# Deeper pipelining of the ScalarE work in the final combine stage: four diagonal buffers and normalisation two trips behind

A Trainium2 kernel in raw Bass, reviewed for correctness before it was run.

## The reference

~~~python
import numpy as np
import jax
import jax.numpy as jnp
def _softmax(x, axis=-1):
    return jax.nn.softmax(x, axis=axis)
def _gelu(x):
    return jax.nn.gelu(x, approximate=True)
def _silu(x):
    return jax.nn.silu(x)
def _sigmoid(x):
    return jax.nn.sigmoid(x)
def _layernorm(x, axis=-1, eps=1e-05):
    m = jnp.mean(x, axis=axis, keepdims=True)
    v = jnp.var(x, axis=axis, keepdims=True)
    return (x - m) / jnp.sqrt(v + eps)
def _scatter_add(tgt, idx, src, axis=0):
    return tgt.at[idx].add(src)
def _segment_sum(src, seg, n):
    return jax.ops.segment_sum(src, seg, n)
kernel_name = 'mk_xattn_seq_d1_seqx_r4_6f484b'
def setup_inputs(seed: int=0):
    np.random.seed(seed)
    _w = jnp.asarray
    def _rec_inputs():
        import jax
        import jax.numpy as jnp
        _rk = jax.random.key(seed)
        x = -0.0002928 + 1 * jax.random.normal(jax.random.fold_in(_rk, 1), (16, 256, 256), jnp.float32)
        _lenS = 256 - jax.random.randint(jax.random.fold_in(_rk, 7), (16,), 0, max(1, 256 // 4) + 1, jnp.int32)
        _lenS2 = 256 - jax.random.randint(jax.random.fold_in(_rk, 8), (16,), 0, max(1, 256 // 4) + 1, jnp.int32)
        _ctx_1024P = jax.random.normal(jax.random.fold_in(_rk, 11), (16, 16, 256), jnp.float32)
        _ctx_1024c = jax.random.dirichlet(jax.random.fold_in(_rk, 511), 0.3 * jnp.ones((16,), jnp.float32), (16, 256))
        _ctx_1024t = jnp.einsum('bsk,bkd->bsd', _ctx_1024c, _ctx_1024P)
        _ctx_1024t = _ctx_1024t * jax.lax.rsqrt(jnp.mean(jnp.square(_ctx_1024t)) + 1e-12) * 0.953939
        ctx_1024 = -1.39393e-06 + 0.999914 * (_ctx_1024t + 0.3 * jax.random.normal(jax.random.fold_in(_rk, 611), (16, 256, 256), jnp.float32))
        return (x, ctx_1024)
    x, ctx_1024 = _rec_inputs()
    def _L0_xattn_setup():
        import jax, jax.numpy as jnp
        import numpy as np
        B, S, SE, D, H, FF, E, K = (2, 512, 512, 256, 16, 1024, 8, 2)
        HD = D // H
        def _layernorm(x, g, b):
            m = x.mean(-1, keepdims=True)
            v = ((x - m) ** 2).mean(-1, keepdims=True)
            return (x - m) / jnp.sqrt(v + 1e-05) * g + b
        def _attn(q_in, k_in, v_in, wq, bq, wk, bk, wv, bv, wo, bo, causal):
            Bq, Sq, Dm = q_in.shape
            Sk = k_in.shape[1]
            Q = (q_in @ wq + bq).reshape(Bq, Sq, H, HD)
            Kp = (k_in @ wk + bk).reshape(Bq, Sk, H, HD)
            V = (v_in @ wv + bv).reshape(Bq, Sk, H, HD)
            scores = jnp.einsum('bqhd,bkhd->bhqk', Q, Kp) / jnp.sqrt(jnp.float32(HD))
            if causal:
                mask = jnp.tril(jnp.ones((Sq, Sk), bool))
                scores = jnp.where(mask, scores, -jnp.inf)
            a = jax.nn.softmax(scores, axis=-1)
            o = jnp.einsum('bhqk,bkhd->bqhd', a, V).reshape(Bq, Sq, Dm)
            return o @ wo + bo
        def _moe(x, rw, rb, w1, b1, w2, b2):
            T = x.shape[0] * x.shape[1]
            xf = x.reshape(T, D)
            router_weights = jax.nn.softmax(xf @ rw + rb, axis=-1)
            topw, topi = jax.lax.top_k(router_weights, K)
            topw = jax.nn.softmax(topw, axis=-1)
            combine = jnp.zeros((T, E), xf.dtype).at[jnp.arange(T)[:, None], topi].add(topw)
            h = jax.nn.gelu(jnp.einsum('td,edf->etf', xf, w1) + b1[:, None, :], approximate=False)
            eo = jnp.einsum('etf,efd->etd', h, w2) + b2[:, None, :]
            out = jnp.einsum('etd,te->td', eo, combine)
            return out.reshape(x.shape)
        key = jax.random.key(seed)
        ks = jax.random.split(key, 32)
        w = lambda k, shape: jax.random.normal(k, shape, jnp.float32) * 0.02
        inp = {'x': jax.random.normal(ks[0], (B, S, D), jnp.float32), 'encoder_output': jax.random.normal(ks[1], (B, SE, D), jnp.float32), 'sa_wq': w(ks[2], (D, D)), 'sa_bq': jnp.zeros((D,), jnp.float32), 'sa_wk': w(ks[3], (D, D)), 'sa_bk': jnp.zeros((D,), jnp.float32), 'sa_wv': w(ks[4], (D, D)), 'sa_bv': jnp.zeros((D,), jnp.float32), 'sa_wo': w(ks[5], (D, D)), 'sa_bo': jnp.zeros((D,), jnp.float32), 'ca_wq': w(ks[6], (D, D)), 'ca_bq': jnp.zeros((D,), jnp.float32), 'ca_wk': w(ks[7], (D, D)), 'ca_bk': jnp.zeros((D,), jnp.float32), 'ca_wv': w(ks[8], (D, D)), 'ca_bv': jnp.zeros((D,), jnp.float32), 'ca_wo': w(ks[9], (D, D)), 'ca_bo': jnp.zeros((D,), jnp.float32), 'ln1_g': jnp.ones((D,), jnp.float32), 'ln1_b': jnp.zeros((D,), jnp.float32), 'ln2_g': jnp.ones((D,), jnp.float32), 'ln2_b': jnp.zeros((D,), jnp.float32), 'ln3_g': jnp.ones((D,), jnp.float32), 'ln3_b': jnp.zeros((D,), jnp.float32), 'router_w': w(ks[10], (D, E)), 'router_b': jnp.zeros((E,), jnp.float32), 'e_w1': w(ks[11], (E, D, FF)), 'e_b1': jnp.zeros((E, FF), jnp.float32), 'e_w2': w(ks[12], (E, FF, D)), 'e_b2': jnp.zeros((E, D), jnp.float32)}
        return inp
    _L0_xattn_all = _L0_xattn_setup()
    _L0_xattn_in = {k: v for k, v in _L0_xattn_all.items() if k in ('sa_wq', 'sa_bq', 'sa_wk', 'sa_bk', 'sa_wv', 'sa_bv', 'sa_wo', 'sa_bo', 'ca_wq', 'ca_bq', 'ca_wk', 'ca_bk', 'ca_wv', 'ca_bv', 'ca_wo', 'ca_bo', 'ln1_g', 'ln1_b', 'ln2_g', 'ln2_b', 'ln3_g', 'ln3_b', 'router_w', 'router_b', 'e_w1', 'e_b1', 'e_w2', 'e_b2')}
    del _L0_xattn_all
    return {'x': x, 'ctx_1024': ctx_1024, 'L0_xattn_sa_wq': _L0_xattn_in['sa_wq'], 'L0_xattn_sa_bq': _L0_xattn_in['sa_bq'], 'L0_xattn_sa_wk': _L0_xattn_in['sa_wk'], 'L0_xattn_sa_bk': _L0_xattn_in['sa_bk'], 'L0_xattn_sa_wv': _L0_xattn_in['sa_wv'], 'L0_xattn_sa_bv': _L0_xattn_in['sa_bv'], 'L0_xattn_sa_wo': _L0_xattn_in['sa_wo'], 'L0_xattn_sa_bo': _L0_xattn_in['sa_bo'], 'L0_xattn_ca_wq': _L0_xattn_in['ca_wq'], 'L0_xattn_ca_bq': _L0_xattn_in['ca_bq'], 'L0_xattn_ca_wk': _L0_xattn_in['ca_wk'], 'L0_xattn_ca_bk': _L0_xattn_in['ca_bk'], 'L0_xattn_ca_wv': _L0_xattn_in['ca_wv'], 'L0_xattn_ca_bv': _L0_xattn_in['ca_bv'], 'L0_xattn_ca_wo': _L0_xattn_in['ca_wo'], 'L0_xattn_ca_bo': _L0_xattn_in['ca_bo'], 'L0_xattn_ln1_g': _L0_xattn_in['ln1_g'], 'L0_xattn_ln1_b': _L0_xattn_in['ln1_b'], 'L0_xattn_ln2_g': _L0_xattn_in['ln2_g'], 'L0_xattn_ln2_b': _L0_xattn_in['ln2_b'], 'L0_xattn_ln3_g': _L0_xattn_in['ln3_g'], 'L0_xattn_ln3_b': _L0_xattn_in['ln3_b'], 'L0_xattn_router_w': _L0_xattn_in['router_w'], 'L0_xattn_router_b': _L0_xattn_in['router_b'], 'L0_xattn_e_w1': _L0_xattn_in['e_w1'], 'L0_xattn_e_b1': _L0_xattn_in['e_b1'], 'L0_xattn_e_w2': _L0_xattn_in['e_w2'], 'L0_xattn_e_b2': _L0_xattn_in['e_b2']}
def reference(x, ctx_1024, L0_xattn_sa_wq, L0_xattn_sa_bq, L0_xattn_sa_wk, L0_xattn_sa_bk, L0_xattn_sa_wv, L0_xattn_sa_bv, L0_xattn_sa_wo, L0_xattn_sa_bo, L0_xattn_ca_wq, L0_xattn_ca_bq, L0_xattn_ca_wk, L0_xattn_ca_bk, L0_xattn_ca_wv, L0_xattn_ca_bv, L0_xattn_ca_wo, L0_xattn_ca_bo, L0_xattn_ln1_g, L0_xattn_ln1_b, L0_xattn_ln2_g, L0_xattn_ln2_b, L0_xattn_ln3_g, L0_xattn_ln3_b, L0_xattn_router_w, L0_xattn_router_b, L0_xattn_e_w1, L0_xattn_e_b1, L0_xattn_e_w2, L0_xattn_e_b2):
    import jax
    import jax.numpy as jnp
    def _L0_xattn_ref(x, encoder_output, sa_wq, sa_bq, sa_wk, sa_bk, sa_wv, sa_bv, sa_wo, sa_bo, ca_wq, ca_bq, ca_wk, ca_bk, ca_wv, ca_bv, ca_wo, ca_bo, ln1_g, ln1_b, ln2_g, ln2_b, ln3_g, ln3_b, router_w, router_b, e_w1, e_b1, e_w2, e_b2):
        import jax, jax.numpy as jnp
        import numpy as np
        B, S, SE, D, H, FF, E, K = (2, 512, 512, 256, 16, 1024, 8, 2)
        HD = D // H
        def _layernorm(x, g, b):
            m = x.mean(-1, keepdims=True)
            v = ((x - m) ** 2).mean(-1, keepdims=True)
            return (x - m) / jnp.sqrt(v + 1e-05) * g + b
        def _attn(q_in, k_in, v_in, wq, bq, wk, bk, wv, bv, wo, bo, causal):
            Bq, Sq, Dm = q_in.shape
            Sk = k_in.shape[1]
            Q = (q_in @ wq + bq).reshape(Bq, Sq, H, HD)
            Kp = (k_in @ wk + bk).reshape(Bq, Sk, H, HD)
            V = (v_in @ wv + bv).reshape(Bq, Sk, H, HD)
            scores = jnp.einsum('bqhd,bkhd->bhqk', Q, Kp) / jnp.sqrt(jnp.float32(HD))
            if causal:
                mask = jnp.tril(jnp.ones((Sq, Sk), bool))
                scores = jnp.where(mask, scores, -jnp.inf)
            a = jax.nn.softmax(scores, axis=-1)
            o = jnp.einsum('bhqk,bkhd->bqhd', a, V).reshape(Bq, Sq, Dm)
            return o @ wo + bo
        def _moe(x, rw, rb, w1, b1, w2, b2):
            T = x.shape[0] * x.shape[1]
            xf = x.reshape(T, D)
            router_weights = jax.nn.softmax(xf @ rw + rb, axis=-1)
            topw, topi = jax.lax.top_k(router_weights, K)
            topw = jax.nn.softmax(topw, axis=-1)
            combine = jnp.zeros((T, E), xf.dtype).at[jnp.arange(T)[:, None], topi].add(topw)
            h = jax.nn.gelu(jnp.einsum('td,edf->etf', xf, w1) + b1[:, None, :], approximate=False)
            eo = jnp.einsum('etf,efd->etd', h, w2) + b2[:, None, :]
            out = jnp.einsum('etd,te->td', eo, combine)
            return out.reshape(x.shape)
        x = _layernorm(x + _attn(x, x, x, sa_wq, sa_bq, sa_wk, sa_bk, sa_wv, sa_bv, sa_wo, sa_bo, True), ln1_g, ln1_b)
        x = _layernorm(x + _attn(x, encoder_output, encoder_output, ca_wq, ca_bq, ca_wk, ca_bk, ca_wv, ca_bv, ca_wo, ca_bo, False), ln2_g, ln2_b)
        x = _layernorm(x + _moe(x, router_w, router_b, e_w1, e_b1, e_w2, e_b2), ln3_g, ln3_b)
        return x
    x = _L0_xattn_ref(x, ctx_1024, L0_xattn_sa_wq, L0_xattn_sa_bq, L0_xattn_sa_wk, L0_xattn_sa_bk, L0_xattn_sa_wv, L0_xattn_sa_bv, L0_xattn_sa_wo, L0_xattn_sa_bo, L0_xattn_ca_wq, L0_xattn_ca_bq, L0_xattn_ca_wk, L0_xattn_ca_bk, L0_xattn_ca_wv, L0_xattn_ca_bv, L0_xattn_ca_wo, L0_xattn_ca_bo, L0_xattn_ln1_g, L0_xattn_ln1_b, L0_xattn_ln2_g, L0_xattn_ln2_b, L0_xattn_ln3_g, L0_xattn_ln3_b, L0_xattn_router_w, L0_xattn_router_b, L0_xattn_e_w1, L0_xattn_e_b1, L0_xattn_e_w2, L0_xattn_e_b2)
    return x
_drawn_inputs = setup_inputs
def setup_inputs(seed=0):
    import zlib
    import numpy as np
    out = dict(_drawn_inputs(seed))
    spreads = {'L0_xattn_sa_bq': (0.0, 0.8),
     'L0_xattn_sa_bk': (0.0, 0.8),
     'L0_xattn_sa_bv': (0.0, 0.1),
     'L0_xattn_sa_bo': (0.0, 0.1),
     'L0_xattn_ca_bq': (0.0, 0.8),
     'L0_xattn_ca_bk': (0.0, 0.8),
     'L0_xattn_ca_bv': (0.0, 0.1),
     'L0_xattn_ca_bo': (0.0, 0.1),
     'L0_xattn_ln1_g': (1.0, 0.2),
     'L0_xattn_ln1_b': (0.0, 0.1),
     'L0_xattn_ln2_g': (1.0, 0.2),
     'L0_xattn_ln2_b': (0.0, 0.1),
     'L0_xattn_ln3_g': (1.0, 0.2),
     'L0_xattn_ln3_b': (0.0, 0.1),
     'L0_xattn_router_b': (0.0, 0.1),
     'L0_xattn_e_b1': (0.0, 0.341),
     'L0_xattn_e_b2': (0.0, 0.1)}
    factors = {'L0_xattn_sa_wq': 8.0,
     'L0_xattn_sa_wk': 8.0,
     'L0_xattn_sa_wv': 3.009,
     'L0_xattn_ca_wq': 8.0,
     'L0_xattn_ca_wk': 8.0}
    for name, (base, spread) in spreads.items():
        noise = np.random.default_rng([zlib.crc32(name.encode()), seed]).standard_normal(out[name].shape)
        drawn = base * np.exp(spread * noise) if base else spread * noise
        out[name] = jnp.asarray(drawn.astype(out[name].dtype))
    for name, factor in factors.items():
        out[name] = (out[name] * factor).astype(out[name].dtype)
    return out
~~~

## The kernel before

This version passed the check below.

Parts that the change does not touch are left out, as marked.

~~~python
import concourse.bass as bass
from concourse import mybir
from contextlib import ExitStack
F32 = mybir.dt.float32
F32R = mybir.dt.float32r
BF16 = mybir.dt.bfloat16
I32 = mybir.dt.int32
ALU = mybir.AluOpType
ACT = mybir.ActivationFunctionType
AX = mybir.AxisListType
P = 128
B, S, D, H = 16, 256, 256, 16
HD = D // H
ST = S // P
DC = D // P
HC = P // HD
G = 4
GH = H // G
VW = 32
ITEMS = 2 * B
PARTS = 3
MROW = P - 1
SCALE = float(HD) ** -0.5
MASKED = -1.0e30
EPS = 1e-5
E, FF, K = 8, 1024, 2
T = B * S
NT = T // P
BLK = 256
BT = BLK // P
FJ = FF // P
NBLK = (T * K + E * (BLK - 1)) // BLK
LOGB = BLK.bit_length() - 1
NH = NBLK * BT
LAG = 2
WCOLS = DC * FF + FJ * D
# ... lines 37 to 79 left out
def attention_program(nc, x, ctxt, sa, ca, ln1, ln2, router, tables, out):
    stack = ExitStack()
    with stack:
        def sb(name, shape, dt=F32):
            return stack.enter_context(nc.sbuf_tensor(name, shape, dt))
        def sem(name):
            return stack.enter_context(nc.semaphore(name))
        def two(make, name, *a):
            return [make(f"{name}{k}", *a) for k in range(2)]
        x1 = nc.dram_tensor("x1_scratch", (B, P, ST, D), F32, kind="Internal").ap()
        bounce = nc.dram_tensor("qk_bounce", (2, 2, 2, HD, HC * DC * S), F32, kind="Internal").ap()
# ... lines 91 to 97 left out
        rb_sb = sb("rb_sb", [E, 1])
        ident = tables.ident
        ident_bf = sb("ident_bf", [P, P], BF16)
        mask_qk = sb("mask_qk", [P, ST, P], BF16)
# ... lines 102 to 142 left out
        def bank(name):
            return stack.enter_context(nc.psum_tensor(name, [P, 512], F32))
# ... lines 145 to 270 left out
        def _(eng):
            g = nc.gpsimd
            g.memset(ident[:, :], 0.0).then_inc(pool_chain, 1)
            g.memset(mask_qk[:, :, :], 0.0).then_inc(pool_chain, 1)
            g.memset(eps[:, :], EPS).then_inc(const_made, 1)
            g.memset(minus_half[:, :], -0.5).then_inc(const_made, 1)
            g.memset(minus_one[:, :], -1.0).then_inc(const_made, 1)
            eng.wait_ge(pool_chain, 2)
            g.affine_select(out=ident[:, :], in_=ident[:, :], compare_op=ALU.not_equal, fill=1.0, base=0,
                            pattern=[[-1, P]], channel_multiplier=1).then_inc(pool_chain, 1)
            g.affine_select(out=mask_qk[:, :, :], in_=mask_qk[:, :, :], compare_op=ALU.is_ge, fill=MASKED, base=0,
                            pattern=[[0, ST], [-1, P]], channel_multiplier=1).then_inc(const_made, 1)
            eng.wait_ge(pool_chain, 3)
            g.tensor_copy(ident_bf[:, :], ident[:, :]).then_inc(const_made, 1)
            g.memset(ones_row[:, :], 1.0).then_inc(ones_made, 1)
            g.memset(q_stack[0][:, :, :].bitcast(F32), 0.0).then_inc(zeroed[0], 1)
# ... lines 287 to 289 left out
            def cycle(c):
# ... lines 291 to 294 left out
                def masked(group):
                    if now.exists() and not now.cross:
                        eng.wait_ge(act_exp, c.count(H, 0, GH * (group + 1)))
                        g.tensor_tensor(mask_carrier[:, :], eps[:, :], minus_half[:, :], ALU.add)
                        diagonal = probs[group % 2][:, :, :, 0:P].rearrange("p h t q -> p (h t) q")
                        g.affine_select(out=diagonal, in_=diagonal, compare_op=ALU.is_ge, fill=0.0, base=0,
                                        pattern=[[0, GH * ST], [1, P]], channel_multiplier=-1).then_inc(pool_masked, 1)
                if done.exists():
# ... lines 303 to 334 left out
        def _(eng):
# ... lines 336 to 348 left out
            def cycle(c):
# ... lines 350 to 365 left out
                def project(q, bk, ready, done):
# ... lines 367 to 371 left out
                    for i in range(DC):
                        last = a.activation(proj_hi[q][:, i, :], misc[bk][:, i * S:(i + 1) * S], ACT.Identity,
                                            bias=qk_bias[w + q][:, i:i + 1])
                    last.then_inc(done, 1)
                for h in range(H):
# ... lines 377 to 392 left out
                    if h == 2 and done.exists():
                        eng.wait_ge(pool_shift, c.count(1, -2, 1))
                        for t in range(ST):
                            last = a.activation(z[j][:, t, :], y[j][:, t, :], ACT.Identity, scale=rstd[j][:, t:t + 1],
                                                bias=shift[j][:, t:t + 1])
                        last.then_inc(act_z, 1)
# ... lines 399 to 417 left out
                    if h == 10 and done.exists() and done.cross:
                        eng.wait_ge(pe_lt, c.count(1, -2 - B, 1))
                        a.activation(logits_t[:, :], misc[0][0:E, 0:S], ACT.Identity, bias=rb_sb[:, 0:1]).then_inc(act_lt, 1)
                    if h == 11 and now.exists():
                        from_values(0, 1)
# ... lines 423 to 432 left out
        def _(eng):
# ... lines 434 to 449 left out
            def cycle(c):
# ... lines 451 to 455 left out
                def divide(n, pair):
                    eng.wait_ge(pe_tr, c.count(2, n, pair + 1))
                    got = misc[0][:, :].rearrange("p (k w) -> p k w", w=VW)
                    v.reciprocal(inv_sum[:, :], got[:, :, HD]).then_inc(dve_inv, 1)
                    eng.wait_ge(dve_inv, c.count(2, n, pair + 1))
                    wait(eng, pe_ot, c.count(1, n, 0))
                    for t in range(ST):
                        last = v.tensor_tensor(
                            heads[:, t, pair * P:(pair + 1) * P].rearrange("p (k d) -> p k d", d=HD),
                            got[:, 8 * t:8 * t + 8, 0:HD],
                            inv_sum[:, 8 * t:8 * t + 8].unsqueeze(2).to_broadcast([P, 8, HD]), ALU.mult)
                    last.then_inc(dve_tr, 1)
# ... lines 468 to 557 left out
        def _(eng):
            pe = nc.tensor
            eng.wait_ge(const_made, 5)
            def split_product(dst, left_hi, left_lo, right_hi, right_lo):
                for i in range(DC):
                    for n, (l, r) in enumerate(((left_hi, right_hi), (left_hi, right_lo), (left_lo, right_hi))):
                        last = pe.matmul(dst, l(i), r(i), start=(i == 0 and n == 0), stop=(i == DC - 1 and n == 2))
                return last
            def cycle(c):
# ... lines 567 to 569 left out
                def values(n, g):
# ... lines 571 to 579 left out
                    for t in range(ST):
                        q0 = P * t if not it.cross else 0
                        for hh in range(GH):
                            last = pe.matmul(av_bank[VW * hh:VW * hh + VW, q0:S], v_aug[k][:, t, GH * g + hh, :],
                                             probs[g % 2][:, hh, t, 0:S - q0] if t else probs[g % 2][:, hh, t, :],
                                             start=(t == 0), stop=(t == ST - 1), tile_position=(0, VW * hh))
                    last.then_inc(pe_av, 1)
                def max_rows(n, half, free, count):
# ... lines 588 to 592 left out
                    for t in range(ST):
                        last = pe.transpose(misc[0][0:H // 2, t * P:(t + 1) * P],
                                            maxima[it.parity][:, t, half * H // 2:(half + 1) * H // 2], ident[:, :])
                    last.then_inc(pe_mt, 1)
                def head_rows(n, pair, count):
# ... lines 598 to 600 left out
                    for t in range(ST):
                        for gi in range(2):
                            last = pe.transpose(misc[0][:, (2 * t + gi) * P:(2 * t + gi + 1) * P],
                                                heads_t[2 * pair + gi][:, t * P:(t + 1) * P], ident[:, :])
                    last.then_inc(pe_tr, 1)
                for h in range(H):
                    if smax.exists():
# ... lines 608 to 611 left out
                        if smax.cross:
                            for t in range(ST):
                                last = pe.matmul(sbk[:, t * S:(t + 1) * S], qs[0:MROW, h, t * P:(t + 1) * P],
                                                 ks[0:MROW, h, :], start=True, stop=True)
                        else:
                            pe.matmul(sbk[:, 0:S], qs[0:MROW, h, P:S], ks[0:MROW, h, :], start=True, stop=False)
                            pe.matmul(sbk[:, S:S + P], qs[0:MROW, h, 0:P], ks[0:MROW, h, 0:P], start=False, stop=False)
                            last = pe.matmul(sbk[:, P:P + S], ident_bf[:, :], mask_qk[:, :, :].rearrange("p t k -> p (t k)"),
                                             start=False, stop=True)
                        last.then_inc(pe_s, 1)
                    if now.exists():
# ... lines 623 to 628 left out
                        if now.cross:
                            for t in range(ST):
                                last = pe.matmul(tbk[:, t * S:(t + 1) * S], ks[:, h, t * P:(t + 1) * P], qs[:, h, :],
                                                 start=True, stop=True)
                        else:
                            pe.matmul(tbk[:, 0:S], ks[:, h, 0:P], qs[:, h, :], start=True, stop=True)
                            last = pe.matmul(tbk[:, S:S + P], ks[:, h, P:S], qs[:, h, P:S], start=True, stop=True)
                        last.then_inc(pe_t, 1)
                    w = "c" if proj.cross else "s"
                    kv_hi, kv_lo = (ct_hi[p], ct_lo[p]) if proj.cross else (xt_hi[p], xt_lo[p])
                    if h == 0 and proj.exists():
                        eng.wait_ge(ld_x[p], proj.of_parity(16, 16))
                        wait(eng, dve_y, c.count(1, -2, 1))
                        for i in range(DC):
                            for t in range(ST):
                                last = pe.transpose(misc[1][:, i * S + t * P:i * S + (t + 1) * P],
                                                    x_in[p][:, t, i * P:(i + 1) * P], ident[:, :])
                        last.then_inc(pe_xt, 1)
                        if proj.cross:
                            eng.wait_ge(ld_c[p], proj.of_cross(16, 16))
                            wait(eng, dve_v, c.count(1, 0, 1))
                            for i in range(DC):
                                for t in range(ST):
                                    last = pe.transpose(misc[2][:, i * S + t * P:i * S + (t + 1) * P],
                                                        c_in[p][:, t, i * P:(i + 1) * P], ident[:, :])
                            last.then_inc(pe_ct, 1)
                    if h == 1 and now.exists():
# ... lines 656 to 688 left out
                    if h == 7 and done.exists() and done.cross:
# ... lines 690 to 693 left out
                        for i in range(DC):
                            for t in range(ST):
                                last = pe.transpose(misc[0][:, i * S + t * P:i * S + (t + 1) * P],
                                                    x_out[j][:, t, i * P:(i + 1) * P], ident[:, :])
                        last.then_inc(pe_x2t, 1)
                    if h == 8 and fin.exists():
# ... lines 700 to 702 left out
                        for i in range(DC):
                            for t in range(ST):
                                last = pe.transpose(misc[1][:, i * S + t * P:i * S + (t + 1) * P],
                                                    heads[:, t, i * P:(i + 1) * P], ident[:, :])
                        last.then_inc(pe_ot, 1)
                    if h in (9, 10) and smax.exists():
# ... lines 709 to 724 left out
                    if h == 9 and done.exists() and done.cross:
                        eng.wait_ge(act_x2t, c.count(1, -2 - B, 1))
                        for i in range(DC):
                            last = pe.matmul(misc[0][0:E, 0:S], rw_sb[:, i, :], x2t[:, i, :], start=(i == 0), stop=(i == DC - 1))
                        last.then_inc(pe_lt, 1)
                    if h == 11 and done.exists() and done.cross:
                        eng.wait_ge(act_lt, c.count(1, -2 - B, 1))
                        for t in range(ST):
                            last = pe.matmul(misc[0][:, S + t * E:S + (t + 1) * E], logits_t[:, t * P:(t + 1) * P],
                                             ident[0:E, 0:E], start=True, stop=True)
                        last.then_inc(pe_lg, 1)
                    if h == 11 and smax.exists():
# ... lines 737 to 757 left out
class Tables:
    def __init__(self, sb):
        self.lg = sb("lg", [P, NT, E])
        self.ident = sb("ident", [P, P])
        self.rank_w = sb("rank_w", [P, E])
        self.tri_f = sb("tri_f", [P, P])
# ... lines 764 to 786 left out
def moe_program(nc, x2, tables, b1, w1, w2, b2, g3, b3, out):
    by_token = nc.dram_tensor("by_token", (T * K + NBLK * BLK, D), F32, kind="Internal").ap()
    b1_cols = nc.dram_tensor("b1_cols", (P, E, FJ), F32, kind="Internal").ap()
    outer = ExitStack()
    with outer:
        def keep(name, shape, dt=F32):
            return outer.enter_context(nc.sbuf_tensor(name, shape, dt))
# ... lines 794 to 799 left out
        ld_w1 = [outer.enter_context(nc.semaphore(f"m_ldw1{k}")) for k in range(2)]
        ld_w2 = [outer.enter_context(nc.semaphore(f"m_ldw2{k}")) for k in range(2)]
        x2_back = outer.enter_context(nc.semaphore("x2_back"))
# ... lines 803 to 808 left out
        route(nc, b1, tables, weight, expert_of, from_row, to_row, b1_cols, load_w1, load_w2)
        experts(nc, x2, x2_sb, x2_back, w_raw, ld_w1, ld_w2, load_w1, load_w2, b2, expert_of, tables.ident,
                from_row, to_row, by_token, b1_cols)
        combine(nc, x2_sb, x2_back, weight, tables.ident, by_token, g3, b3, out)
def route(nc, b1, tables, weight, expert_of, from_row, to_row, b1_cols, load_w1, load_w2):
    stack = ExitStack()
    with stack:
        def sb(name, shape, dt=F32):
            return stack.enter_context(nc.sbuf_tensor(name, shape, dt))
        def sem(name):
            return stack.enter_context(nc.semaphore(name))
# ... lines 820 to 857 left out
        def bank(name):
            return stack.enter_context(nc.psum_tensor(name, [P, 512], F32))
# ... lines 860 to 866 left out
        CH = 4
        CW = K * NT // CH
# ... lines 869 to 890 left out
        def _(eng):
# ... lines 892 to 898 left out
            for c in range(CH):
                cs = slice(c * CW, (c + 1) * CW)
                eng.wait_ge(at_done, c + 1)
                a.activation(what[:, cs, 1, :], at_tile[:, cs, :], ACT.Identity, scale=tables.part[:, 0:1]).then_inc(parted, 1)
        @block.tensor
        def _(eng):
            pe = nc.tensor
            eng.wait_ge(ld, 16)
            pe.transpose(b1_bank[:, 0:E * FJ], b1_rows[:, :], tables.ident[0:E * FJ, 0:E * FJ]).then_inc(b1t_done, 1)
            eng.wait_ge(both_done, 1)
            every = both[:, :, :].rearrange("p n e -> p (n e)")
            pe.matmul(prefix_bank[:, 0:NT * E], tables.tri[:, :], every, start=True, stop=True)
            pe.matmul(total_bank[:, 0:NT * E], tables.ones[:, :], every, start=True, stop=True).then_inc(counted, 1)
            for c in range(CH):
                eng.wait_ge(numbered, c + 1)
                eng.wait_ge(parted, c + 1)
                for n in range(c * CW, (c + 1) * CW):
                    last = pe.matmul(found_bank[:, 0:2 * NH], at_lane[:, n, :], what[:, n, :, :].rearrange("p a h -> p (a h)"),
                                     start=(n == 0), stop=(n == K * NT - 1))
            last.then_inc(inverted, 1)
# ... lines 919 to 1033 left out
def experts(nc, x2, x2_sb, x2_back, w_raw, ld_w1, ld_w2, load_w1, load_w2, b2, expert_of, ident,
            from_row, to_row, by_token, b1_cols):
    stack = ExitStack()
    with stack:
        def sb(name, shape, dt=F32):
            return stack.enter_context(nc.sbuf_tensor(name, shape, dt))
        def sem(name):
            return stack.enter_context(nc.semaphore(name))
        def two(make, name, *a):
            return [make(f"{name}{k}", *a) for k in range(2)]
        HS = 4
        PIECE = WCOLS // FJ
# ... lines 1046 to 1059 left out
        def bank(name):
            return stack.enter_context(nc.psum_tensor(name, [P, 512], F32))
        HB = 4
# ... lines 1063 to 1109 left out
                        g.indirect_dma_start(by_token, bass.IndirectOffsetOnAxis(ap=to_now[:, t:t + 1], axis=0),
                                             y_rows[:, t, :], None, bounds_check=T * K + NBLK * BLK - 1).then_inc(y_stored, 16)
                if far.exists():
                    wait(eng, ld_x[far.parity], far.of_parity(16 * BT))
                    g.tensor_copy(from_now[far.parity][:, :], from_row[:, bass.ds(far.number * BT, BT)]).then_inc(from_copied, 1)
                    wait(eng, pe_x, c.count(1, 0, 1))
                    eng.wait_ge(from_copied, c.count(1, 2, 1))
                    g.tensor_tensor(carrier[:, :], from_row[:, 0:1], from_row[:, 1:2], ALU.add)
                    for t in range(BT):
                        g.indirect_dma_start(x_rows[far.parity][:, t, :], None, x2.rearrange("b p t d -> (b p t) d"),
                                             bass.IndirectOffsetOnAxis(ap=from_now[far.parity][:, t:t + 1], axis=0),
                                             bounds_check=T - 1).then_inc(ld_x[far.parity], 16)
            run_blocks(eng, cycle)
            eng.wait_ge(y_stored, 16 * BT * NBLK)
        @block.scalar
        def _(eng):
            a = nc.scalar
            def cycle(c):
                near, now = c.block(1), c.block(0)
                j2 = c.parity
                for j in range(FJ):
                    if now.exists():
                        if j == 0:
                            eng.wait_ge(ld_b1[j2], now.of_parity(16, 16))
                        eng.wait_ge(pe_h, c.count(FJ, 0, j + 1))
                        wait(eng, dve_hl, c.count(FJ, 0, j + 1 - HS))
                        wait(eng, pe_y, c.count(FJ, 0, j + 1 - HS))
                        for to in (hh, h):
                            last = a.activation(to[j % HS][:, :], h_bank[j % HB][:, 0:BLK], ACT.Gelu, bias=b1_sb[j2][:, j:j + 1])
                        last.then_inc(act_h, 1)
                    if near.exists():
                        if j == 0:
                            eng.wait_ge(ld_w1[near.parity], near.of_parity(16, 16))
                            wait(eng, pe_h, c.count(FJ, 0, 0))
                        if j == FJ // 2:
                            eng.wait_ge(ld_w2[near.parity], near.of_parity(16, 16))
                            wait(eng, pe_y, c.count(FJ, 0, 0))
                        a.activation(piece(wh[near.parity], j), piece(w_raw[near.parity], j), ACT.Copy).then_inc(act_w, 1)
                        if j == 3:
                            eng.wait_ge(pe_x, c.count(1, 1, 1))
                            a.activation(xh[near.parity][:, :, :], x_bank[:, :].rearrange("p (c t) -> p c t", c=DC),
                                         ACT.Copy).then_inc(act_x, 1)
            run_blocks(eng, cycle)
        @block.vector
        def _(eng):
            v = nc.vector
            def cycle(c):
                near, now, was = c.block(1), c.block(0), c.block(-1)
                for j in range(FJ):
                    if j == LAG and was.exists():
                        eng.wait_ge(pe_y, c.count(FJ, -1, FJ))
                        eng.wait_ge(ld_b2[was.parity], was.of_parity(16, 16))
                        wait(eng, y_stored, c.count(16 * BT, -1, 0))
                        for n in range(BT // 2):
                            last = v.tensor_tensor(y_rows[:, 2 * n:2 * n + 2, :],
                                                   y_bank[was.parity][n][:, :].rearrange("p (t d) -> p t d", d=D),
                                                   b2_sb[was.parity][:, :].unsqueeze(1).to_broadcast([P, 2, D]), ALU.add)
                        last.then_inc(dve_y, 1)
                    if now.exists():
                        eng.wait_ge(act_h, c.count(FJ, 0, j + 1))
                        wait(eng, pe_y, c.count(FJ, 0, j + 1 - HS))
                        v.tensor_tensor(hl[j % HS][:, :], h[j % HS][:, :], hh[j % HS][:, :].bitcast(F32),
                                        ALU.subtract).then_inc(dve_hl, 1)
                    if near.exists():
                        wait(eng, pe_h if j < FJ // 2 else pe_y, c.count(FJ, 0, 0))
                        eng.wait_ge(act_w, c.count(FJ, 1, j + 1))
                        v.tensor_tensor(piece(wl[near.parity], j), piece(w_raw[near.parity], j), piece(wh[near.parity], j).bitcast(F32),
                                        ALU.subtract).then_inc(dve_w, 1)
                        if j == 3:
                            eng.wait_ge(act_x, c.count(1, 1, 1))
                            v.tensor_tensor(xl[near.parity][:, :, :], x_bank[:, :].rearrange("p (c t) -> p c t", c=DC),
                                            xh[near.parity][:, :, :].bitcast(F32), ALU.subtract).then_inc(dve_x, 1)
            run_blocks(eng, cycle)
        @block.tensor
        def _(eng):
            pe = nc.tensor
            def second(c, back, m):
                b = c.block(-back)
                w = [t[b.parity][:, DC * FF + m * D:DC * FF + (m + 1) * D] for t in (wh, wl)]
                eng.wait_ge(dve_hl, c.count(FJ, -back, m + 1))
                if m == 0:
                    wait(eng, dve_y, c.count(1, -2, 1))
                    eng.wait_ge(dve_w, c.count(FJ, 0, FJ))
                for t in range(BT):
                    ts = slice(t * P, (t + 1) * P)
                    for n, (l, r) in enumerate(((hh, w[0]), (hh, w[1]), (hl, w[0]))):
                        last = pe.matmul(y_bank[b.parity][t // 2][:, t % 2 * D:(t % 2 + 1) * D], l[m % HS][:, ts], r,
                                         start=(m == 0 and n == 0 and t % 2 == 0), stop=(m == FJ - 1 and n == 2 and t % 2 == 1))
                last.then_inc(pe_y, 1)
            def cycle(c):
                near, now, was = c.block(1), c.block(0), c.block(-1)
                p = c.parity
                for j in range(FJ):
                    if now.exists():
                        if j == 0:
                            eng.wait_ge(dve_w, c.count(FJ, 0, FJ // 2))
                            eng.wait_ge(dve_x, c.count(1, 0, 1))
                        wait(eng, act_h, c.count(FJ, 0, j + 1 - HB))
                        n = 0
                        for a in range(DC):
                            cols = slice(a * FF + j * P, a * FF + (j + 1) * P)
                            for l, r in ((wh, xh), (wh, xl), (wl, xh)):
                                last = pe.matmul(h_bank[j % HB][:, 0:BLK], l[p][:, cols], r[p][:, a, :],
                                                 start=(n == 0), stop=(n == 3 * DC - 1))
                                n += 1
                        last.then_inc(pe_h, 1)
                    if j < LAG:
                        if was.exists():
                            second(c, 1, FJ - LAG + j)
                    elif now.exists():
                        second(c, 0, j - LAG)
                    if j == 2 and near.exists():
                        eng.wait_ge(ld_x[near.parity], near.of_parity(16 * BT, 16 * BT))
                        wait(eng, dve_x, c.count(1, 0, 1))
                        for a in range(DC):
                            for t in range(BT):
                                last = pe.transpose(x_bank[:, a * BLK + t * P:a * BLK + (t + 1) * P],
                                                    x_rows[near.parity][:, t, a * P:(a + 1) * P], ident[:, :])
                        last.then_inc(pe_x, 1)
            run_blocks(eng, cycle)
def combine(nc, x2_sb, x2_back, weight, ident, by_token, g3, b3, out):
    stack = ExitStack()
    with stack:
        def sb(name, shape, dt=F32):
            return stack.enter_context(nc.sbuf_tensor(name, shape, dt))
        def sem(name):
            return stack.enter_context(nc.semaphore(name))
        R = 5
        g_row, b_row = sb("g3_row", [P, D]), sb("b3_row", [P, D])
        got = [sb(f"got{r}", [P, ST, K, D]) for r in range(R)]
        diagonal = [sb(f"diagonal{k}", [P, ST, K, P]) for k in range(2)]
        y = [stack.enter_context(nc.psum_tensor(f"y3{k}", [P, ST, D], F32)) for k in range(4)]
        stats = [sb(f"stats3{k}", [P, ST, 6]) for k in range(2)]
        mv = [sb(f"mv3{k}", [P, ST, 2]) for k in range(2)]
        ve, minus_mean = sb("ve3", [P, ST]), sb("minus_mean3", [P, ST])
        rstd = [sb(f"rstd3{k}", [P, ST]) for k in range(2)]
        shift = [sb(f"shift3{k}", [P, ST]) for k in range(2)]
        eps, half, minus_one = sb("eps3", [P, ST]), sb("half3", [P, ST]), sb("minus_one3", [P, ST])
        O = 4
        o = [sb(f"o3{k}", [P, ST, D]) for k in range(O)]
        ld, const = sem("f_ld"), sem("f_const")
        landed = [sem(f"f_landed{r}") for r in range(R)]
        normed, scaled, ve_done, mm_done, rs, shifted = (sem(f"f_{n}") for n in ("norm", "scale", "ve", "mm", "rs", "shift"))
        stored = [sem(f"f_stored{k}") for k in range(O)]
        spread, summed, st_d, mean_d, gained = (sem(f"f_{n}") for n in ("spread", "summed", "st", "mean", "gain"))
        block = stack.enter_context(nc.Block())
        rows = by_token[0:T * K, :].rearrange("(p n k) d -> p n k d", p=P, k=K)
        wide = [P, ST, D]
        @block.sync
        def _(eng):
            def load(b):
                eng.dma_start(got[b % R][:, :, :, :], rows[:, b * ST:(b + 1) * ST]).then_inc(landed[b % R], 16)
            load(0)
            eng.dma_start(g_row[:, :], g3.partition_broadcast(P)).then_inc(ld, 16)
            eng.dma_start(b_row[:, :], b3.partition_broadcast(P)).then_inc(ld, 16)
            for b in range(1, R):
                load(b)
            for b in range(B):
                if b + R < B:
                    eng.wait_ge(summed, b + 1)
                    load(b + R)
                if b >= 1:
                    eng.wait_ge(scaled, b)
                    eng.dma_start(out[b - 1].rearrange("(t p) d -> p t d", p=P), o[(b - 1) % O][:, :, :]).then_inc(stored[(b - 1) % O], 16)
            eng.wait_ge(scaled, B)
            eng.dma_start(out[B - 1].rearrange("(t p) d -> p t d", p=P), o[(B - 1) % O][:, :, :]).then_inc(stored[(B - 1) % O], 16)
            for k in range(O):
                eng.wait_ge(stored[k], 16 * B // O)
        @block.gpsimd
        def _(eng):
            g = nc.gpsimd
            g.memset(eps[:, :], EPS).then_inc(const, 1)
            g.memset(half[:, :], -0.5).then_inc(const, 1)
            g.memset(minus_one[:, :], -1.0).then_inc(const, 1)
            eng.wait_ge(const, 3)
            eng.wait_ge(ld, 32)
            for b in range(B + 1):
                if b < B:
                    k = b % 2
                    wait(eng, shifted, b)
                    eng.wait_ge(mean_d, b + 1)
                    g.tensor_tensor(ve[:, :], mv[k][:, :, 1], eps[:, :], ALU.add).then_inc(ve_done, 1)
                    g.tensor_tensor(minus_mean[:, :], mv[k][:, :, 0], minus_one[:, :], ALU.mult).then_inc(mm_done, 1)
                    eng.wait_ge(ve_done, b + 1)
                    g.tensor_tensor(rstd[k][:, :], ve[:, :], half[:, :], ALU.pow).then_inc(rs, 1)
                    eng.wait_ge(rs, b + 1)
                    g.tensor_tensor(shift[k][:, :], minus_mean[:, :], rstd[k][:, :], ALU.mult).then_inc(shifted, 1)
                if b >= 1:
                    eng.wait_ge(normed, b)
                    g.tensor_tensor(o[(b - 1) % O][:, :, :], o[(b - 1) % O][:, :, :], g_row[:, :].unsqueeze(1).to_broadcast(wide),
                                    ALU.mult).then_inc(gained, 1)
        @block.scalar
        def _(eng):
            a = nc.scalar
            for b in range(B + 1):
                if b < B:
                    wait(eng, summed, b - 1)
                    for t in range(ST):
                        for k in range(K):
                            last = a.activation(diagonal[b % 2][:, t, k, :], ident[:, :], ACT.Identity,
                                                scale=weight[k][:, b * ST + t:b * ST + t + 1])
                    last.then_inc(spread, 1)
                if b >= 1:
                    d = b - 1
                    eng.wait_ge(shifted, d + 1)
                    if d >= O:
                        eng.wait_ge(stored[d % O], 16 * (d // O))
                    for t in range(ST):
                        last = a.activation(o[d % O][:, t, :], y[d % 4][:, t, :], ACT.Identity, scale=rstd[d % 2][:, t:t + 1],
                                            bias=shift[d % 2][:, t:t + 1])
                    last.then_inc(normed, 1)
        @block.tensor
        def _(eng):
            pe = nc.tensor
            eng.wait_ge(x2_back, 64)
            for b in range(B):
                eng.wait_ge(landed[b % R], 16 * (b // R + 1))
                eng.wait_ge(spread, b + 1)
                wait(eng, normed, b - 3)
                pe.matmul(y[b % 4][:, :, :].rearrange("p t d -> p (t d)"), ident[:, :],
                          x2_sb[:, b * ST:(b + 1) * ST, :].rearrange("p t d -> p (t d)"), start=True, stop=False)
                for t in range(ST):
                    for k in range(K):
                        last = pe.matmul(y[b % 4][:, t, :], diagonal[b % 2][:, t, k, :], got[b % R][:, t, k, :],
                                         start=False, stop=(t == ST - 1 and k == K - 1))
                last.then_inc(summed, 1)
        @block.vector
        def _(eng):
            v = nc.vector
            eng.wait_ge(ld, 32)
            for b in range(B + 2):
                if b < B:
                    eng.wait_ge(summed, b + 1)
                    wait(eng, mean_d, b - 1)
                    for t in range(ST):
                        last = v.bn_stats(stats[b % 2][:, t, :], y[b % 4][:, t, :])
                    last.then_inc(st_d, 1)
                    eng.wait_ge(st_d, b + 1)
                    for t in range(ST):
                        last = v.bn_aggr(mv[b % 2][:, t, :], stats[b % 2][:, t, :])
                    last.then_inc(mean_d, 1)
                if b >= 2:
                    eng.wait_ge(gained, b - 1)
                    k = (b - 2) % O
                    v.tensor_tensor(o[k][:, :, :], o[k][:, :, :], b_row[:, :].unsqueeze(1).to_broadcast(wide), ALU.add).then_inc(scaled, 1)
def layer_program(nc, x, ctxt, sa, ca, norms, router, expert_w, out):
    x2 = nc.dram_tensor("x2_scratch", (B, P, ST, D), F32, kind="Internal").ap()
    outer = ExitStack()
    with outer:
        tables = Tables(lambda name, shape, dt=F32: outer.enter_context(nc.sbuf_tensor(name, shape, dt)))
        attention_program(nc, x, ctxt, sa, ca, norms[0], norms[1], router, tables, x2)
        b1 = expert_w[1]
        moe_program(nc, x2, tables, b1, expert_w[0], expert_w[2], expert_w[3], *norms[2], out)
_PRE = "L0_xattn_"
_ATT = ["wq", "bq", "wk", "bk", "wv", "bv", "wo", "bo"]
_OUTS = [((B, S, D), "float32")]
def kernel(**inputs):
    import numpy as _np
    import concourse.bacc as _bacc
    from concourse import mybir as _mybir
    from concourse.bass_utils import run_bass_kernel_spmd as _run
    nc = _bacc.Bacc("TRN2", target_bir_lowering=False, num_devices=1)
    arrays = {}
    def given(name):
        a = _np.ascontiguousarray(inputs[name])
        arrays[f"in_{name}_dram"] = a
        return nc.dram_tensor(f"in_{name}_dram", a.shape, _mybir.dt.from_np(a.dtype), kind="ExternalInput").ap()
    x, ctxt = given("x"), given("ctx_1024")
    sa = [given(_PRE + "sa_" + n) for n in _ATT]
    ca = [given(_PRE + "ca_" + n) for n in _ATT]
    norms = [(given(f"{_PRE}ln{k}_g"), given(f"{_PRE}ln{k}_b")) for k in (1, 2, 3)]
    router = [given(_PRE + "router_w"), given(_PRE + "router_b")]
    expert_w = [given(_PRE + n) for n in ("e_w1", "e_b1", "e_w2", "e_b2")]
    out = nc.dram_tensor("out_0_dram", _OUTS[0][0], F32, kind="ExternalOutput").ap()
    layer_program(nc, x, ctxt, sa, ca, norms, router, expert_w, out)
    r = _run(nc, [arrays], core_ids=[0])
    return r.results[0]["out_0_dram"]
~~~

## The change

The combine stage builds diagonal weight matrices on ScalarE, sums the two expert rows and the residual on TensorE, and then normalises on ScalarE with statistics from VectorE and GpSimd. The change lets ScalarE run further ahead. The diagonal ring grows from two to four buffers, so a spread waits for the sum four batches back, and each batch is normalised two trips after its spread instead of one. TensorE should then always find its next diagonals ready, while ScalarE no longer stalls on the statistics chain of the batch just summed.

~~~diff
--- before.py
+++ after.py
@@ -1236,9 +1236,9 @@
             return stack.enter_context(nc.semaphore(name))
         R = 5
         g_row, b_row = sb("g3_row", [P, D]), sb("b3_row", [P, D])
         got = [sb(f"got{r}", [P, ST, K, D]) for r in range(R)]
-        diagonal = [sb(f"diagonal{k}", [P, ST, K, P]) for k in range(2)]
+        diagonal = [sb(f"diagonal{k}", [P, ST, K, P]) for k in range(4)]
         y = [stack.enter_context(nc.psum_tensor(f"y3{k}", [P, ST, D], F32)) for k in range(4)]
         stats = [sb(f"stats3{k}", [P, ST, 6]) for k in range(2)]
         mv = [sb(f"mv3{k}", [P, ST, 2]) for k in range(2)]
         ve, minus_mean = sb("ve3", [P, ST]), sb("minus_mean3", [P, ST])
@@ -1300,18 +1300,18 @@
                                     ALU.mult).then_inc(gained, 1)
         @block.scalar
         def _(eng):
             a = nc.scalar
-            for b in range(B + 1):
+            for b in range(B + 2):
                 if b < B:
-                    wait(eng, summed, b - 1)
+                    wait(eng, summed, b - 3)
                     for t in range(ST):
                         for k in range(K):
-                            last = a.activation(diagonal[b % 2][:, t, k, :], ident[:, :], ACT.Identity,
+                            last = a.activation(diagonal[b % 4][:, t, k, :], ident[:, :], ACT.Identity,
                                                 scale=weight[k][:, b * ST + t:b * ST + t + 1])
                     last.then_inc(spread, 1)
-                if b >= 1:
-                    d = b - 1
+                if b >= 2:
+                    d = b - 2
                     eng.wait_ge(shifted, d + 1)
                     if d >= O:
                         eng.wait_ge(stored[d % O], 16 * (d // O))
                     for t in range(ST):
@@ -1329,9 +1329,9 @@
                 pe.matmul(y[b % 4][:, :, :].rearrange("p t d -> p (t d)"), ident[:, :],
                           x2_sb[:, b * ST:(b + 1) * ST, :].rearrange("p t d -> p (t d)"), start=True, stop=False)
                 for t in range(ST):
                     for k in range(K):
-                        last = pe.matmul(y[b % 4][:, t, :], diagonal[b % 2][:, t, k, :], got[b % R][:, t, k, :],
+                        last = pe.matmul(y[b % 4][:, t, :], diagonal[b % 4][:, t, k, :], got[b % R][:, t, k, :],
                                          start=False, stop=(t == ST - 1 and k == K - 1))
                 last.then_inc(summed, 1)
         @block.vector
         def _(eng):
~~~

## The check

The check is the build for the chip, then a run in the instruction-level simulator with its race detector on. The run must end, and the outputs must be finite and agree with the reference within bounds. The ways it can end:

A. it passes
B. a data race: two accesses to the same memory (SBUF, PSUM or DRAM) that nothing orders, a PSUM bank conflict among them
C. a semaphore race: a wait that different increments can meet, or an increment or clear that is not ordered with a wait and can change what the wait sees
D. deadlock or hang: instructions wait on each other for ever, whether the build finds the cycle, the simulator stops, or the run times out
E. NaN or inf turns up in an output or on the way
F. wrong values: finite, but they differ from the reference by more than the check allows
G. a read of memory that was never written or still holds another tile's data, or an access out of bounds
H. the build refuses the kernel: no space, an operand or instruction that the hardware rules do not allow, or a check of the builder such as low-precision accumulation
I. the chip stops the program with an error

## The review, before the run

B = 16, R = 5, O = 4. The change moves the point where ScalarE waits for `shifted`, so every buffer protected indirectly through ScalarE has to be traced again.

**`diagonal` ring.** ScalarE writes `diagonal[b % 4]` after `wait(eng, summed, b - 3)`, which means batches 0 to b-4 are summed. The last reader of that slot is PE trip b-4. PE reads after `spread >= b + 1`, with the same `% 4`. Safe.

**`y` banks.** Each `y3` tile is 2 × 256 fp32, one full 2 KiB bank. PE rewrites `y[b % 4]` after `normed >= b - 3`, so batch b-4 is normalised. That normalisation waited for `shifted`, which follows `mean_d` and `st_d`, so VectorE's read is finished too. ScalarE reads a bank only after VectorE is done with it. Safe.

**`rstd`, `shift`.** GpSimd trip b overwrites the slot of batch b-2. At the end of trip b-1 it waited `eng.wait_ge(normed, b)` with value b-1, so normalisation b-2 is done. Two slots still suffice.

**`o` ring.** Normalisation d waits `stored[d % O] >= 16 * (d // O)`. The gain waits `normed`, the bias add waits `gained`, and the store waits `scaled`. Safe.

**`mv`, two slots: the place to trust least.** VectorE trip b writes `v.bn_aggr(mv[b % 2]...)`. GpSimd trip b-2 read the same slot for `ve` and `minus_mean`. VectorE's explicit `wait(eng, mean_d, b - 1)` covers only its own work.

- For b >= 3, VectorE trip b-1 ended with `eng.wait_ge(gained, b - 1)` at value b-2. GpSimd raises that in trip b-2 after its `mv` reads. Ordered.
- For b = 2, the `gained` wait stands under `if b >= 2` and comes after the `bn_aggr` of that same trip. Trips 0 and 1 have none. The write of `mv[0]` therefore depends on `summed >= 3` alone for any ordering from another engine.

Before the change, `summed >= 3` was enough. PE trip 2 needs `spread >= 3`. ScalarE issued spread 2 after trip 1 had normalised d = 0, and that began with `shifted >= 1`. GpSimd raises `shifted` after both reads of `mv[0]`.

After the change, ScalarE issues spreads 0, 1 and 2 before any normalisation, because d = 0 now stands in trip 2 behind spread 2. The waits of those spreads have arguments -3, -2 and -1, so they order nothing. PE trips 0 to 2 have `normed` arguments -3, -2 and -1, and their loads are among the first five, which wait for nothing. No path leads from GpSimd trip 0 to VectorE trip 2.

So GpSimd's reads of `mv[0]` for batch 0 and VectorE's write of `mv[0]` for batch 2 are unordered. In simulated time GpSimd probably reads well before, so values may come out right. A detector that follows semaphore order should still report the pair. Trip 3 is covered again: spread 3 follows normalisation 0, and `gained >= 1` was waited in trip 2.

**Deadlock.** ScalarE trip b needs `shifted >= b - 1`. That needs PE trip b-2, which needs `spread >= b - 1` and `normed >= b - 5`, both from earlier ScalarE trips. GpSimd trip b ends on `normed >= b`, given by ScalarE trip b+1, which needs only `shifted >= b` from GpSimd trip b-1. No cycle.

**Counts.** The loop now runs 18 trips. There are 16 spreads and d runs 0 to 15, so `normed` reaches 16, the last value GpSimd waits for. For d = 15 the wait is `stored[3] >= 48`, met by stores 3, 7 and 11.

**Semaphores.** Every wait that the change touches is still met by one ordered producer. `landed[r]` is reused only after `summed`, which implies the earlier load was awaited.

**Space and operands.** Two more diagonals add 2 × 2 KiB per partition, small against the 224 KiB that the Trainium skill's SBUF page gives. Shapes and dtypes are unchanged, and every `diagonal` slot is written before it is read.

**Numerics.** The arithmetic is identical.

Chances: A 0.13, B 0.80, C 0.02, D 0.02, E 0.005, F 0.01, G 0.005, H 0.005, I 0.005.

Forecast: B

## The result

The version failed with a data race.

~~~text
RaceCondition: Single-core race (core 0)
WRITE(mv30) without proper synchronization with prior op READ(mv30) which is Pool instruction #795, but this WRITE is only synchronized with Pool instructions through #791.
Prior Instruction I-12073 :  PL TensorTensor wait:S[f_mean]>=1 out=[dt.float32@ve3_set:[[2, 128], [1, 2]]] in=[dt.float32@mv30_set+1:[[4, 128], [2, 2]], dt.float32@eps3_set:[[2, 128], [1, 2]]] op=AluOpType.add  update:S[f_ve]++1
Current Instruction I-12516 : DVE BNStatsAggregate wait:S[f_st]>=3 out=[dt.float32@mv30_set:[[4, 128], [1, 2]]] in=[dt.float32@stats30_set:[[12, 128], [1, 6]]] 
~~~

## The repair

A later version passed the same check. Against the failing version:

~~~diff
--- before.py
+++ after.py
@@ -1234,19 +1234,19 @@
             return stack.enter_context(nc.sbuf_tensor(name, shape, dt))
         def sem(name):
             return stack.enter_context(nc.semaphore(name))
         R = 5
         g_row, b_row = sb("g3_row", [P, D]), sb("b3_row", [P, D])
         got = [sb(f"got{r}", [P, ST, K, D]) for r in range(R)]
         diagonal = [sb(f"diagonal{k}", [P, ST, K, P]) for k in range(4)]
         y = [stack.enter_context(nc.psum_tensor(f"y3{k}", [P, ST, D], F32)) for k in range(4)]
         stats = [sb(f"stats3{k}", [P, ST, 6]) for k in range(2)]
-        mv = [sb(f"mv3{k}", [P, ST, 2]) for k in range(2)]
+        mv = [sb(f"mv3{k}", [P, ST, 2]) for k in range(4)]
         ve, minus_mean = sb("ve3", [P, ST]), sb("minus_mean3", [P, ST])
         rstd = [sb(f"rstd3{k}", [P, ST]) for k in range(2)]
         shift = [sb(f"shift3{k}", [P, ST]) for k in range(2)]
         eps, half, minus_one = sb("eps3", [P, ST]), sb("half3", [P, ST]), sb("minus_one3", [P, ST])
         O = 4
         o = [sb(f"o3{k}", [P, ST, D]) for k in range(O)]
         ld, const = sem("f_ld"), sem("f_const")
         landed = [sem(f"f_landed{r}") for r in range(R)]
         normed, scaled, ve_done, mm_done, rs, shifted = (sem(f"f_{n}") for n in ("norm", "scale", "ve", "mm", "rs", "shift"))
@@ -1282,20 +1282,20 @@
             g.memset(half[:, :], -0.5).then_inc(const, 1)
             g.memset(minus_one[:, :], -1.0).then_inc(const, 1)
             eng.wait_ge(const, 3)
             eng.wait_ge(ld, 32)
             for b in range(B + 1):
                 if b < B:
                     k = b % 2
                     wait(eng, shifted, b)
                     eng.wait_ge(mean_d, b + 1)
-                    g.tensor_tensor(ve[:, :], mv[k][:, :, 1], eps[:, :], ALU.add).then_inc(ve_done, 1)
-                    g.tensor_tensor(minus_mean[:, :], mv[k][:, :, 0], minus_one[:, :], ALU.mult).then_inc(mm_done, 1)
+                    g.tensor_tensor(ve[:, :], mv[b % 4][:, :, 1], eps[:, :], ALU.add).then_inc(ve_done, 1)
+                    g.tensor_tensor(minus_mean[:, :], mv[b % 4][:, :, 0], minus_one[:, :], ALU.mult).then_inc(mm_done, 1)
                     eng.wait_ge(ve_done, b + 1)
                     g.tensor_tensor(rstd[k][:, :], ve[:, :], half[:, :], ALU.pow).then_inc(rs, 1)
                     eng.wait_ge(rs, b + 1)
                     g.tensor_tensor(shift[k][:, :], minus_mean[:, :], rstd[k][:, :], ALU.mult).then_inc(shifted, 1)
                 if b >= 1:
                     eng.wait_ge(normed, b)
                     g.tensor_tensor(o[(b - 1) % O][:, :, :], o[(b - 1) % O][:, :, :], g_row[:, :].unsqueeze(1).to_broadcast(wide),
                                     ALU.mult).then_inc(gained, 1)
         @block.scalar
@@ -1340,19 +1340,19 @@
             for b in range(B + 2):
                 if b < B:
                     eng.wait_ge(summed, b + 1)
                     wait(eng, mean_d, b - 1)
                     for t in range(ST):
                         last = v.bn_stats(stats[b % 2][:, t, :], y[b % 4][:, t, :])
                     last.then_inc(st_d, 1)
                     eng.wait_ge(st_d, b + 1)
                     for t in range(ST):
-                        last = v.bn_aggr(mv[b % 2][:, t, :], stats[b % 2][:, t, :])
+                        last = v.bn_aggr(mv[b % 4][:, t, :], stats[b % 2][:, t, :])
                     last.then_inc(mean_d, 1)
                 if b >= 2:
                     eng.wait_ge(gained, b - 1)
                     k = (b - 2) % O
                     v.tensor_tensor(o[k][:, :, :], o[k][:, :, :], b_row[:, :].unsqueeze(1).to_broadcast(wide), ALU.add).then_inc(scaled, 1)
 def layer_program(nc, x, ctxt, sa, ca, norms, router, expert_w, out):
     x2 = nc.dram_tensor("x2_scratch", (B, P, ST, D), F32, kind="Internal").ap()
     outer = ExitStack()
     with outer:
~~~

## Which parts matter

Each of these was run through the same check:

- only the part of the repair at lines 1243 to 1243 (from `mv = [sb(f"mv3{k}", [P, ST, 2]) for k in range(2)]`) of the failing version: failed with a data race, as before
- only the part of the repair at lines 1291 to 1292 (from `g.tensor_tensor(ve[:, :], mv[k][:, :, 1], eps[:, :], ALU.add).then_inc`) of the failing version: was refused by the build ("IndexError: list index out of range /   line 1362, in layer_program: moe_program(nc, x2, tables, b1, expert_w[0], expert_w[2], expert_w[3], *norms[2], out) /   line 812, in moe_program: combine(nc, x2_sb, x2_back, weight, tables.ident, by_token, g3, b3, out)")
- only the part of the repair at lines 1349 to 1349 (from `last = v.bn_aggr(mv[b % 2][:, t, :], stats[b % 2][:, t, :])`) of the failing version: was refused by the build ("IndexError: list index out of range /   line 1362, in layer_program: moe_program(nc, x2, tables, b1, expert_w[0], expert_w[2], expert_w[3], *norms[2], out) /   line 812, in moe_program: combine(nc, x2_sb, x2_back, weight, tables.ident, by_token, g3, b3, out)")
- the repair without its part at lines 1243 to 1243 (from `mv = [sb(f"mv3{k}", [P, ST, 2]) for k in range(2)]`) of the failing version: was refused by the build ("IndexError: list index out of range /   line 1362, in layer_program: moe_program(nc, x2, tables, b1, expert_w[0], expert_w[2], expert_w[3], *norms[2], out) /   line 812, in moe_program: combine(nc, x2_sb, x2_back, weight, tables.ident, by_token, g3, b3, out)")
- the repair without its part at lines 1291 to 1292 (from `g.tensor_tensor(ve[:, :], mv[k][:, :, 1], eps[:, :], ALU.add).then_inc`) of the failing version: gave wrong values ("output 0 (16, 256, 256): relative error 2.688e-02 (under 2e-2 is asked for); farthest at (11, 73, 192): 9.56668758392334 for 8.440881729125977")
- the repair without its part at lines 1349 to 1349 (from `last = v.bn_aggr(mv[b % 2][:, t, :], stats[b % 2][:, t, :])`) of the failing version: failed with a data race, as before

## Why

**The pair the tool names.** The write is `DVE BNStatsAggregate wait:S[f_st]>=3` into `mv30`. VectorE waits `eng.wait_ge(st_d, b + 1)` before `bn_aggr`, so the value 3 is trip b = 2, and `mv[b % 2]` is slot 0.

The read is `PL TensorTensor wait:S[f_mean]>=1`. GpSimd waits `eng.wait_ge(mean_d, b + 1)`, so this is its trip 0, the `ve` add on `mv[0]`. The read takes elements 1 and 3, the write elements 0 and 1, so they share element 1.

**Why nothing orders them.** VectorE's only direct wait on GpSimd is `eng.wait_ge(gained, b - 1)`, which stands under `if b >= 2` and after the `bn_aggr` of its trip. Before the write of trip 2 that wait has not run once. `wait(eng, mean_d, b - 1)` covers VectorE's own work.

What is left is `eng.wait_ge(summed, b + 1)`, the value 3, reached through TensorE and ScalarE:

- In the version before, ScalarE trip 1 normalised d = 0 after `eng.wait_ge(shifted, d + 1)`, and only then came spread 2. TensorE trip 2 waits `spread >= 3`, so `summed >= 3` implied that GpSimd had finished its trip 0 reads.
- After the change `d = b - 2` first runs in ScalarE trip 2, behind spread 2. The spreads' `wait(eng, summed, b - 3)` and TensorE's `wait(eng, normed, b - 3)` have arguments of at most 0 in trips 0 to 3. The path to GpSimd is gone, so the write is ordered only after Pool instruction #791, while the read is #795.

By the code, the later normalisation alone removes the path. Four diagonals with the normalisation left at `d = b - 1` would keep it (not run).

**What the repair does.** Three places change together: four `mv` slots, reads from `mv[b % 4]`, writes to `mv[b % 4]`. VectorE trip 2 then writes a fresh slot. The first reuse is trip 4, after trip 3 has waited `gained >= 2`. GpSimd raises that in trip 2, long after its trip 0 reads. Later trips follow the same pattern. This is a cure: the conflicting reuse no longer exists.

**What the part runs decide.**

- The allocation alone still races, because both indices stay `% 2`.
- Either index alone, or both without the allocation, ends in `IndexError: list index out of range`.
- Allocation and reads without the write index still race: the write of trip 2 still falls on slot 0.
- Allocation and writes without the read index no longer race but give wrong values, 2.688e-02. Batches with b % 4 of 2 or 3 then read the statistics of batch b - 2. The farthest element is in batch 11, which reads slot 1, last written for batch 9.

So the write index removes the race, the allocation makes it legal, and the read index keeps the values right. All three are needed.

**What is not settled.** The printed message names only the `ve` read. The `minus_mean` read of the same trip lies equally unordered by the code, but no message shows it. A third slot, or `wait(eng, shifted, b - 1)` before `bn_aggr`, should also suffice (not run). Which instruction #791 is cannot be told from the text.

## On a chip

It could do harm: if GpSimd ran late, batch 0 would be normalised with the mean or variance of batch 2, finite but wrong, with nothing shown that would raise an error. This rests on the code and on the Trainium skill's "Trainium Architecture — The Big Picture", which says that engines run independently and that unsynchronised access to the same memory is a real hazard. How often the timing would go wrong is not shown.

## The review in hindsight

The forecast was right, down to the pair of instructions. The step that decided it was treating trip 2 apart from b >= 3: the `gained` wait "comes after the `bn_aggr` of that same trip", so the first reuse of `mv[0]` hung on `summed >= 3`. The review then followed that value back through spread 2 to the normalisation of d = 0, before and after the change, and found the link to `shifted` gone.

Its claim that trip 3 on is covered fits the passing repair, whose reuse rests on the same `gained` wait.

Two small gaps are without effect here. Of the two reasons given for trip 3, the `gained` wait is the one that covers its write of `mv[1]`; that spread 3 follows normalisation 0 reaches GpSimd trip 0, not the trip 1 that reads `mv[1]`. The deadlock paragraph leaves out VectorE's own `gained` wait and ScalarE's `stored` wait. Adding them closes no cycle, and the repaired version, with the same waits, ran to its end.

## What to carry to other kernels

When a consumer stage is moved a trip later, list every buffer that its wait protected indirectly, including buffers that the stage never touches: here ScalarE's wait on `shifted` guarded `mv`, which only VectorE and GpSimd use. Check the first reuse of each slot by itself, because a wait with an argument of zero or below orders nothing, and a wait under `if b >= 2` orders nothing in the trips that skip it, nor what stands before it in the first trip that runs it. When a ring is deepened, change the allocation, the write index and the read index together: with the reads left on the old index the race went away and the values were wrong.
